# A change to a kernel

A Trainium2 kernel in raw Bass. Each change is traced through the code before it is run; then its result is given, and at the end why.

## The inputs

From the reference program:

~~~python
kernel_name = 'mk_seq_postln_d2_jaxref_r8_20d063'
~~~

The reference program's inputs, by name, type and shape:

~~~text
L0_attn_x: float32 [1, 2048, 256]
L0_attn_Wq: float32 [256, 256]
L0_attn_bq: float32 [256]
L0_attn_Wk: float32 [64, 256]
L0_attn_bk: float32 [64]
L0_attn_Wv: float32 [64, 256]
L0_attn_bv: float32 [64]
L0_attn_Wo: float32 [256, 256]
L0_attn_bo: float32 [256]
L0_ffn_gate_w: float32 [256, 768]
L0_ffn_up_w: float32 [256, 768]
L0_ffn_down_w: float32 [768, 256]
L0_ffn_gate_scale: float32 [768]
L0_ffn_up_scale: float32 [768]
L0_ffn_down_scale: float32 [256]
L1_attn_wq: float32 [256, 256]
L1_attn_wk: float32 [256, 256]
L1_attn_wv: float32 [256, 256]
L1_attn_wo: float32 [256, 256]
L1_ffn_w_gate: float32 [1024, 256]
L1_ffn_w_up: float32 [1024, 256]
L1_ffn_w_down: float32 [256, 1024]
~~~

## The kernel

This version passes the check below. Parts that the changes do not touch are left out, as marked.

~~~python
import numpy as np
import concourse.bass as bass
from concourse import mybir
from contextlib import ExitStack
FP32 = mybir.dt.float32
BF16 = mybir.dt.bfloat16
INT32 = mybir.dt.int32
ACT = mybir.ActivationFunctionType
ALU = mybir.AluOpType
AX = mybir.AxisListType
P = 128
S = 2048
D = 256
DC = D // P
NT = S // P
TB = 4
NB = NT // TB
W = TB * P
HD = 16
HEADS = 16
HG = 4
NG = HEADS // HG
# ... lines 23 to 26 left out
KV = (NG * HD, HEADS * HD)
VOFF = (HEADS * HD + KV[0], HEADS * HD + KV[1])
SWAPPED = VOFF[0] + KV[0]
WIDTHS = (SWAPPED + HEADS * HD + KV[0], 3 * HEADS * HD)
PROJ = (((0, SWAPPED, P), (P, SWAPPED + P, P), (2 * P, SWAPPED + 2 * P, KV[0])),
        tuple((P * c, None, P) for c in range(4)))
NPROJ = (len(PROJ[0]), len(PROJ[1]))
PARTS = 3
PR = PARTS * HD
SLOTS = 3
FF = (768, 1024)
FC = (FF[0] // P, FF[1] // P)
# ... lines 39 to 46 left out
KEYS_END = [max(q for q in range(NQ) if QUADS[q][1] // TB == c) for c in range(NB)]
def width(c, i):
    return min(W, P * (i + 1) - W * c)
def units_of(T):
    out = []
    for c in range(T + 1):
        for i in range(TB * T, TB * T + TB):
            n = W // width(c, i) if width(c, i) in (P, W // 2) else 1
            if i == 1:
                n = 1
            out += [(c, i, tuple(range(h, h + n))) for h in range(0, HG, n)]
    return out
TOP = NB - 1
LOW = [u for T in range(TOP) for u in units_of(T)]
HIGH = units_of(TOP)
# ... lines 62 to 64 left out
TURN_AT = {T_END[T] + 2: T for T in range(TOP)}
def cols(u):
    return width(u[0], u[1]) * len(u[2])
_ends = [NHIGH - 1 + sum(len(units_of(t)) for t in range(T + 1)) for T in range(2)]
SHIFT_AFTER = {_ends[0] + 5: 0, _ends[1] + 7: 1}
DENSE_AT = {}
for _T in range(TOP):
# ... lines 72 to 75 left out
DENSE_AT[20] = [("xT", 0, 0), ("xT", 0, 1), ("xT", 1, 0), ("xT", 1, 1)]
for _k, _q in enumerate((22, 24, 29, 32, 34, 36)):
    DENSE_AT.setdefault(_q, []).append(("round", _k))
RINGED = ("unit", "shift", "turn", "oT", "y", "xT", "down", "x2T")
SHIFT_TOP, SHIFT_TOP_LAST = 22, 19
def plan_stage(last):
    out, u, due, done = [], 0, 0, 0
    n_units, kept, pace = (NHIGH, 0, 3) if last else (len(UNITS), 4, 2)
    def fill():
        nonlocal u, done
        while u < n_units - kept and done + cols(UNITS[u]) // 2 <= due * pace // 2:
            done += cols(UNITS[u])
            out.append(("unit", u))
            if u in SHIFT_AFTER:
                out.append(("shift", SHIFT_AFTER[u]))
            u += 1
    for q in range(NQ):
        if q == 2:
            out.append(("shift", 2))
        if q == (SHIFT_TOP_LAST if last else SHIFT_TOP):
            assert u >= NHIGH
            out.append(("shift", TOP))
        for pair in range(2):
            out.append(("scores", q, pair))
            due += W - QUADS[q][2]
            fill()
        if q > 0:
            out.append(("pv", q - 1))
            due += 2 * (W - QUADS[q - 1][2])
            fill()
        if q in TURN_AT:
            out.append(("turn", TURN_AT[q]))
        if last:
            out += DENSE_AT.get(q, [])
    out.append(("pv", NQ - 1))
    if not last:
        out += [("unit", k) for k in range(u, n_units)]
        out.append(("turn", TOP))
    return out
def plan_after(L):
    out = [("sqrt", 2)]
    for T in range(NB):
        if T == 0:
            among = {0: [("turn", TOP)], 1: [("oT", TOP, 0), ("oT", TOP, 1), ("ln", 2)],
                     2: [("xT", 2, 0), ("xT", 2, 1), ("y", TOP, 0), ("y", TOP, 1)],
                     3: [("sqrt", TOP)], 4: [("ln", TOP)], 5: [("xT", TOP, 0), ("xT", TOP, 1)]}
        else:
            among = {1: [("down", T - 1, 0), ("down", T - 1, 1)], 2: [("sqrt2", T - 1)], 3: [("ln2", T - 1)]}
            if L == 0:
                among[4] = [("x2T", T - 1, 0), ("x2T", T - 1, 1)]
        for n in range(FC[L]):
            out.append(("gu", T, n))
            out += among.get(n, [])
    return out
def ringed(plan):
    return [x for x in plan if x[0] in RINGED]
STAGE = plan_stage(False)
LAST = plan_stage(True)
NE = len(ringed(STAGE))
NFIRST = len(LOW) + 2
BASE_LAST = NFIRST + NE * (NG - 1)
assert NE % len(RING) == 0
_low = []
for _k in range(len(LOW)):
# ... lines 140 to 151 stand in the diff
    return 1 + _low.index(item)
def entry_after(plan, *item):
    return 1 + ringed(plan).index(item)
def tail_entry(L, *item):
    return BASE_LAST + 1 + TAIL[L].index(item)
def high_end(c):
    return entry_after(STAGE, "unit", max(k for k in range(NHIGH) if UNITS[k][0] == c))
def block_index(n, T):
    return NB * n + T
def network_kernel(nc, x, xT_d, wqkv_d, bqk_d, bv_d, wo_d, bo_d, gate_d, up_d, down_d,
                   gs_d, us_d, ds_d, rope_d, out):
    ctx = ExitStack()
    with ctx:
        def sb(name, shape, dt=FP32):
            return ctx.enter_context(nc.sbuf_tensor(name, shape, dt))
        def sem(name):
            return ctx.enter_context(nc.semaphore(name))
        X = sb("X", [P, NT, D])
        O = sb("O", [P, NT, D])
        xT = sb("xT", [P, DC, S])
        maxbuf = sb("maxbuf", [P, 2 * 4096])
        KT1 = maxbuf[:, 0:4096].bitcast(BF16).rearrange("p (T h w) -> p T h w", T=NB, h=HG)
        QT1 = maxbuf[:, 4096:8192].bitcast(BF16).rearrange("p (T h w) -> p T h w", T=NB, h=HG)
        spvbuf = sb("spvbuf", [P, 2 * 4096])
        KT2 = spvbuf[:, 0:4096].bitcast(BF16).rearrange("p (T h w) -> p T h w", T=NB, h=HG)
        QT2 = spvbuf[:, 4096:8192].bitcast(BF16).rearrange("p (T h w) -> p T h w", T=NB, h=HG)
        PB = sb("PB", [P, 2, HG, W])
        VG = sb("VG", [P, NT, HG, 32])
        OT = sb("OT", [P, 2, W])
        wqkv = sb("wqkv", [P, DC, WIDTHS[1]])
        wo = sb("wo", [P, DC, D])
        bqk = sb("bqk", [P, 2 * NPROJ[0]])
        bv = sb("bv", [1, KV[0]])
        bo = sb("bo", [1, D])
        ones_row = sb("ones_row", [1, P])
        rope = sb("rope", [P, 2, S])
        ra = sb("ra", [P, W])
        rb = sb("rb", [P, W])
        rf = sb("rf", [P, 2, W])
        rest = sb("rest", [P, 2, W])
        parts = sb("parts", [P, SLOTS, PARTS, W], BF16)
        vrow = sb("vrow", [P, TB, KV[1]])
        sh = sb("sh", [P, 2, PARTS * HG * TB], BF16)
        shT = sb("shT", [PARTS * HG * TB, 2, P], BF16)
        pm = sb("pm", [P, NB, TB, HG, NB])
        negm = sb("negm", [P, NB, TB, HG])
        rm = sb("rm", [P, TB, HG])
        rden = sb("rden", [P, NB, TB, HG])
# ... lines 200 to 206 left out
        gs = sb("gs", [P, FC[0]])
        us = sb("us", [P, FC[0]])
        ds = sb("ds", [P, D])
        sl = sb("sl", [P, 2, W])
        yt = sb("yt", [P, 2, 2, D])
        WG = [maxbuf[:, 0:DC * FF[L]].rearrange("p (c n) -> p c n", c=DC) for L in range(2)]
        WU = [maxbuf[:, 2048:2048 + DC * FF[L]].rearrange("p (c n) -> p c n", c=DC) for L in range(2)]
        WD = [maxbuf[:, 4096:4096 + FC[L] * D].rearrange("p (c n) -> p c n", c=FC[L]) for L in range(2)]
        tmpa = maxbuf[:, 6144:6144 + 768]
        tmpb = maxbuf[:, 6144 + 768:6144 + 2 * 768]
        hid = [PB[:, :, :, :].rearrange("p a h w -> p (a h) w"),
               spvbuf[:, 4096:8192].rearrange("p (n w) -> p n w", w=W)]
        ps = ctx.enter_context(nc.psum_tensor("ps", [P, 8, W], FP32))
        ACC = 6
        q_s = [nc.dram_tensor(f"q_s{L}", [NG, HG, PR, S], BF16).ap() for L in range(2)]
        k_s = [nc.dram_tensor(f"k_s{L}", [NG, KH[L], PR, S], BF16).ap() for L in range(2)]
        v_s = [nc.dram_tensor(f"v_s{L}", [S, KV[L]], FP32).ap() for L in range(2)]
        names = ("proj_ready proj_read hi_done rest_done mid_done lo_done v_ready v_copied v_stored "
                 "ring_ready ring_read neg_max shift_step shift_done "
                 "s_ready exp_done pv_done ot_copied o_step "
                 "ln_step var_done sqrt_done ln_done var2_done sqrt2_done gu_ready silu_done hid_done ln2_done").split()
        only0 = "rope_a rope_b rope_f".split()
        sems = []
        for L in range(2):
            s = {n: sem(f"{n}{L}") for n in names + (only0 if L == 0 else [])}
            for kind in ("ak", "aq", "bk", "bq"):
                for T in range(NB):
                    s[kind, T] = sem(f"{kind}{T}_{L}")
            s["stored"] = [sem(f"stored{r}_{L}") for r in range(SLOTS)]
            s["ffw"] = sem(f"ffw{L}")
            s["wload"] = sem(f"wload{L}")
            sems.append(s)
        x_in = sem("x_in")
        xT_in = [sem(f"xT_in{T}") for T in range(NB)]
        w_in = sem("w_in")
        b_in = sem("b_in")
        rope_in = [sem(f"rope_in{T}") for T in range(NB)]
# ... lines 244 to 253 left out
        block = ctx.enter_context(nc.Block())
        def units_before(L, T, r):
            return len([u for u in range(NPROJ[L] * T) if u % SLOTS == r])
        def sp_store(sp, L, T):
            z = sems[L]
            for j, (_, _, rows) in enumerate(PROJ[L]):
                u = NPROJ[L] * T + j
                dst, c = (q_s, j) if j < DC else (k_s, j - DC)
                dst = dst[L].rearrange("g h r s -> (g h) r s")
                heads = rows // HD
                sp.wait_ge(z["lo_done"], u + 1)
                for k in range(PARTS):
                    sp.dma_start(dst[P // HD * c:P // HD * c + heads, HD * k:HD * k + HD, W * T:W * T + W],
                                 parts[0:rows, u % SLOTS, k, :]).then_inc(z["stored"][u % SLOTS], 16)
            sp.wait_ge(z["v_copied"], 2 * (T + 1))
            sp.dma_start(v_s[L][W * T:W * T + W, :].rearrange("(t p) c -> p t c", p=P), vrow[:, :, 0:KV[L]])\
                .then_inc(z["v_stored"], 16)
        def sp_stored(sp, L, T):
            z = sems[L]
            for r in range(SLOTS):
                sp.wait_ge(z["stored"][r], 16 * PARTS * units_before(L, T + 1, r))
            sp.wait_ge(z["v_stored"], 16 * (T + 1))
        def sp_max_keys(sp, L, n, T, entries=None):
# ... lines 277 to 284 left out
        def sp_max_queries(sp, L, n, T, entries=None):
# ... lines 286 to 293 left out
        def sp_spv_keys(sp, L, n, T, quads=None):
# ... lines 295 to 303 left out
        def sp_spv_queries(sp, L, n, T, quads=None):
# ... lines 305 to 309 left out
        def sp_shift(sp, L, T, entries):
            z = sems[L]
            wait_count(sp, passed_sp, z["ring_read"], entries)
# ... lines 313 to 338 left out
        def _(sp):
            for c in range(DC):
                sp.dma_start(wqkv[:, c, 0:WIDTHS[0]], wqkv_d[0][c * P:c * P + P, :]).then_inc(w_in, 16)
            sp.dma_start(bqk[:, :], bqk_d[:, :]).then_inc(w_in, 16)
            sp.dma_start(bv[:, :], bv_d[:, :]).then_inc(w_in, 16)
            for T in range(NB):
                for c in range(DC):
                    sp.dma_start(xT[:, c, W * T:W * T + W], xT_d[c * P:c * P + P, W * T:W * T + W])\
                        .then_inc(xT_in[T], 16)
                sp.dma_start(rope[:, :, W * T:W * T + W], rope_d[:, :, W * T:W * T + W]).then_inc(rope_in[T], 16)
# ... lines 349 to 354 left out
            for L in range(2):
                z = sems[L]
                sp.dma_start(wo[:, :, :], wo_d[L].rearrange("(c p) n -> p c n", p=P)).then_inc(z["wload"], 16)
                for T in range(NB):
                    sp_store(sp, L, T)
                    sp_stored(sp, L, T)
                    if L == 1 and T == 0:
                        sp.wait_ge(sems[0]["ring_ready"], tail_entry(0, "down", TOP, 1))
                    sp_max_keys(sp, L, 0, T)
                    sp_max_queries(sp, L, 0, T)
                for T in range(TOP):
                    sp_spv_keys(sp, L, 0, T)
                    sp_spv_queries(sp, L, 0, T)
                sp_spv_keys(sp, L, 0, TOP)
                if L == 0:
                    for c in range(DC):
                        sp.dma_start(wqkv[:, c, :], wqkv_d[1][c * P:c * P + P, :]).then_inc(sems[1]["wload"], 16)
                for T in range(2):
                    sp_shift(sp, L, T, first_entry("shift", T))
                with sp.Fori(0, NG - 1) as g:
                    sp_stage(sp, L, g)
                sp_spv_queries(sp, L, NG - 1, TOP, NQ * (NG - 1))
                for T in (2, TOP):
                    sp_shift(sp, L, T, BASE_LAST + entry_after(LAST, "shift", T))
                sp.wait_ge(z["ring_ready"], tail_entry(L, "unit", NHIGH - 1))
                sp.wait_ge(z["bq", TOP], BQ * NG)
# ... lines 381 to 383 left out
                if L == 0:
                    sp.wait_ge(z["ring_ready"], tail_entry(0, "y", TOP, 1))
# ... lines 386 to 390 left out
        def pool_rest(pool, L, u, rows):
            z = sems[L]
            pool.wait_ge(z["hi_done"], u + 1)
            if u >= 2:
                pool.wait_ge(z["lo_done"], u - 1)
            pool.tensor_tensor(rest[0:rows, u % 2, :], rf[0:rows, u % 2, :], parts[0:rows, u % SLOTS, 0, :],
                               ALU.subtract).then_inc(z["rest_done"], 1)
        def pool_low(pool, L, u, rows):
            z = sems[L]
            pool.wait_ge(z["mid_done"], u + 1)
            pool.tensor_tensor(parts[0:rows, u % SLOTS, 2, :], rest[0:rows, u % 2, :], parts[0:rows, u % SLOTS, 1, :],
                               ALU.subtract).then_inc(z["lo_done"], 1)
        def pool_shift(pool, L, n, T):
            z = sems[L]
            wait_count(pool, passed_pool, z["neg_max"], block_index(n, T) + 1)
            m = negm[:, T, :, :]
            def place(k):
                return sh[:, T % 2, HG * TB * k:HG * TB * k + HG * TB].rearrange("p (h t) -> p t h", t=TB)
            st = 3 * block_index(n, T) + 1
            pool.tensor_copy(place(0), m).then_inc(z["shift_step"], 1)
            wait_count(pool, passed_pool, z["shift_step"], st)
            pool.tensor_tensor(rm[:, :, :], m, place(0), ALU.subtract).then_inc(z["shift_step"], 1)
            wait_count(pool, passed_pool, z["shift_step"], st + 1)
            pool.tensor_copy(place(1), rm[:, :, :]).then_inc(z["shift_step"], 1)
            wait_count(pool, passed_pool, z["shift_step"], st + 2)
            pool.tensor_tensor(place(2), rm[:, :, :], place(1), ALU.subtract).then_inc(z["shift_done"], 1)
        @block.gpsimd
        def _(pool):
            pool.memset(ones_row[:, :], 1.0).then_inc(const_step, 1)
# ... lines 420 to 426 left out
                               pattern=[[-1, P]], channel_multiplier=1).then_inc(const_step, 1)
            pool.affine_select(out=mask_kq[:, :], in_=mask_kq[:, :], compare_op=ALU.is_ge, fill=NEG, base=0,
                               pattern=[[1, P]], channel_multiplier=-1).then_inc(const_step, 1)
            pool.wait_ge(const_step, 7)
            pool.tensor_copy(identb[:, :], ident[:, :]).then_inc(const_step, 1)
            pool.wait_ge(const_step, 8)
            pool.memset(KT2[6 * HD:6 * HD + PARTS, :, :, :].rearrange("p T h w -> p (T h w)"), 1.0).then_inc(fill_step, 1)
            pool.wait_ge(fill_step, 1)
            pool.memset(VG[:, :, :, HD:32].rearrange("p t h c -> p (t h) c"), 0.0).then_inc(fill_step, 1)
            pool.wait_ge(fill_step, 2)
            pool.memset(VG[:, :, :, HD:HD + 1].rearrange("p t h c -> p (t h) c"), 1.0).then_inc(fill_step, 1)
            for L in range(2):
                for T in range(NB):
                    for j in range(NPROJ[L]):
                        if L == 0:
                            pool_rest(pool, L, NPROJ[L] * T + j, PROJ[L][j][2])
                        if j > 0:
                            pool_low(pool, L, NPROJ[L] * T + j - 1, PROJ[L][j - 1][2])
                    pool_low(pool, L, NPROJ[L] * T + NPROJ[L] - 1, PROJ[L][-1][2])
                for T in range(TOP):
                    pool_shift(pool, L, 0, T)
                with pool.Fori(0, NG - 1) as g:
                    pool_shift(pool, L, g, TOP)
                    for T in range(TOP):
                        pool_shift(pool, L, g + 1, T)
                pool_shift(pool, L, NG - 1, TOP)
        def pe_ring(pe, L, e):
            if not (isinstance(e, int) and e < len(RING)):
                pe.wait_ge(sems[L]["ring_read"], e - len(RING) + 1)
        def pe_unit(pe, L, n, unit, before, e, bank):
            z = sems[L]
            c, i, heads = unit
            w = width(c, i)
            fresh = before is None or before[1] // TB != i // TB
# ... lines 461 to 465 left out
            diag = W * c + w == P * (i + 1)
            for k, h in enumerate(heads):
                hk = h if KH[L] > 1 else 0
                o = w * k
                last = pe.matmul(ps[:, bank, o:o + w], QT1[0:6 * HD, i // TB, h, P * (i % TB):P * (i % TB) + P],
                                 KT1[0:6 * HD, c, hk, 0:w], start=True, stop=not diag)
                if diag:
                    last = pe.matmul(ps[:, bank, o + w - P:o + w], identb[:, :], mask_qk[:, :],
                                     start=False, stop=True)
            last.then_inc(z["ring_ready"], 1)
        def pe_scores(pe, L, g, q, pair):
# ... lines 477 to 484 left out
            for h in (2 * pair, 2 * pair + 1):
                hk = h if KH[L] > 1 else 0
                diag = j >= TB * T
                last = pe.matmul(ps[:, h, off:W], KT2[0:6 * HD + PARTS, c, hk, P * (j % TB):P * (j % TB) + P],
                                 QT2[0:6 * HD + PARTS, T, h, off:W], start=True, stop=not diag)
                if diag:
                    last = pe.matmul(ps[:, h, off:off + P], identb[:, :], mask_kq[:, :], start=False, stop=True)
            last.then_inc(z["s_ready"], 1)
        def pe_pv(pe, L, g, q):
            z = sems[L]
            T, j, off = QUADS[q]
            first = j == 0
            if first:
                pe.wait_ge(z["ot_copied"], OTC_C + NB * g + T)
            pe.wait_ge(z["exp_done"], EXP_C + 2 * (NQ * g + q) + 2)
            for h in range(HG):
                hk = h if KH[L] > 1 else 0
                last = pe.matmul(ps[32 * h:32 * h + 32, ACC, off:W], VG[:, j, hk, :], PB[:, q % 2, h, off:W],
                                 start=first, stop=q == T_END[T])
            last.then_inc(z["pv_done"], 1)
        def pe_shift(pe, L, n, T, e, bank):
# ... lines 506 to 508 left out
            pe.matmul(ps[0:PARTS * HG * TB, bank, 0:P], sh[:, T % 2, :], identb[:, :], start=True, stop=True)\
                .then_inc(z["ring_ready"], 1)
        def pe_turn(pe, L, g, T, e, bank):
            z = sems[L]
            pe.wait_ge(z["ot_copied"], OTC_C + NB * g + T + 1)
            pe_ring(pe, L, e)
            for t in range(TB):
                last = pe.transpose(ps[:, bank, P * t:P * t + P], OT[:, T % 2, P * t:P * t + P], ident[:, :])
            last.then_inc(z["ring_ready"], 1)
        def pe_stage(pe, L, g, plan, base):
            e = 0
            before = None
            for item in plan:
# ... lines 522 to 524 left out
                elif what == "pv":
                    pe_pv(pe, L, g, k)
                elif what in RINGED:
                    bank = RING[(NFIRST + e) % len(RING)]
                    if what == "shift":
                        pe_shift(pe, L, g if k >= 2 else g + 1, k, base + e, bank)
                    elif what == "unit":
                        pe_unit(pe, L, g if k < NHIGH else g + 1, UNITS[k], before, base + e, bank)
                        before = UNITS[k]
                    elif what == "turn":
                        pe_turn(pe, L, g, k, base + e, bank)
# ... lines 536 to 573 stand in the diff
            e = tail_entry(L, *item) - 1
            bank = RING[e % len(RING)]
            if what == "oT":
                pe.wait_ge(z["ring_read"], tail_entry(L, "turn", T))
            elif what == "y":
                if T == 0 and k == 0:
                    pe.wait_ge(z["wload"], 16 if L == 0 else 48)
                    if L == 0:
                        pe.wait_ge(b_in, 64)
                pe.wait_ge(z["ring_read"], tail_entry(L, "oT", T, 1))
            elif what == "xT":
                pe.wait_ge(z["ln_done"], TB * (T + 1))
            elif what == "down":
                pe.wait_ge(z["hid_done"], FC[L] * (T + 1))
            elif what == "x2T":
                pe.wait_ge(z["ln2_done"], TB * (T + 1))
            pe_ring(pe, L, e)
            if what in ("oT", "xT", "x2T"):
                src = O if what == "oT" else X
                for t in range(TB):
                    last = pe.transpose(ps[:, bank, P * t:P * t + P], src[:, TB * T + t, P * k:P * k + P],
                                        ident[:, :])
            for t in (2 * k, 2 * k + 1):
                dst = ps[:, bank, D * (t % 2):D * (t % 2) + D]
                i = TB * T + t
                if what == "y":
                    for c in range(DC):
                        last = pe.matmul(dst, xT[:, c, P * i:P * i + P], wo[:, c, :],
                                         start=c == 0, stop=L == 1 and c == DC - 1)
                    if L == 0:
                        last = pe.matmul(dst, ones_row[:, :], bo[:, :], start=False, stop=True)
                elif what == "down":
                    for n in range(FC[L]):
                        last = pe.matmul(dst, hid[T % 2][:, n, P * t:P * t + P], WD[L][:, n, :],
                                         start=n == 0, stop=n == FC[L] - 1)
            last.then_inc(z["ring_ready"], 1)
        def pe_hidden(pe, L, T, n):
            z = sems[L]
            if n == 0:
                pe.wait_ge(z["ring_read"], tail_entry(L, "xT", T, 1))
# ... lines 614 to 618 left out
            k = FC[L] * T + n
            b = 2 * (k % 2)
            if k >= 2:
                pe.wait_ge(z["hid_done"], k - 1)
            for o, w in ((0, WG[L]), (1, WU[L])):
                for c in range(DC):
                    last = pe.matmul(ps[:, b + o, :], w[:, c, P * n:P * n + P], xT[:, c, W * T:W * T + W],
                                     start=c == 0, stop=c == DC - 1)
            last.then_inc(z["gu_ready"], 1)
        def pe_behind(pe, L, plan):
            for item in plan:
                if item[0] == "gu":
                    pe_hidden(pe, L, *item[1:])
                elif item[0] not in RINGED:
                    continue
                elif item[0] == "turn":
                    e = tail_entry(L, *item) - 1
                    pe_turn(pe, L, NG - 1, TOP, e, RING[e % len(RING)])
                else:
                    pe_dense(pe, L, item)
        @block.tensor
        def _(pe):
            pe.wait_ge(const_step, 8)
            pe.wait_ge(w_in, 16 * (DC + 2))
            for L in range(2):
                z = sems[L]
                pe.sem_inc(z["pv_done"], PV_C)
                if L == 1:
# ... lines 647 to 655 stand in the diff
                            pe.wait_ge(sems[0]["ring_read"], BASE_LAST + len(TAIL[0]))
                        if what == "low":
                            pe_unit(pe, L, 0, LOW[k], LOW[k - 1] if k else None, e, bank)
                        else:
                            pe_shift(pe, L, 0, k, e, bank)
                    elif what in RINGED:
                        pe_dense(pe, 0, item)
                with pe.Fori(0, NG - 1) as g:
                    pe_stage(pe, L, g, STAGE, NFIRST + NE * g)
                pe_stage(pe, L, NG - 1, LAST, BASE_LAST)
                pe_behind(pe, L, AFTER[L])
        def act_sqrt(act, L, what, T):
            z = sems[L]
            second = what == "sqrt2"
            rs = rstd[:, int(second), TB * T:TB * T + TB]
            act.wait_ge(z["var2_done" if second else "var_done"], T + 1)
            act.activation(rs, rs, ACT.Sqrt).then_inc(z["sqrt2_done" if second else "sqrt_done"], 1)
        def act_stage(act, L, g, plan, base):
            z = sems[L]
            for q in range(NQ):
                T, j, off = QUADS[q]
                for pair in range(2):
# ... lines 678 to 680 left out
                    act.activation(PB[:, q % 2, 2 * pair:2 * pair + 2, off:W], ps[:, 2 * pair:2 * pair + 2, off:W],
                                   ACT.Exp, scale=SCALE).then_inc(z["exp_done"], 1)
                if plan is LAST:
                    for item in DENSE_AT.get(q, []):
                        if item[0] == "sqrt":
                            act_sqrt(act, L, *item)
                done = [t for t in range(NB) if q == min(T_END[t] + 1, NQ - 1)]
                for t in done:
                    act.wait_ge(z["pv_done"], PV_C + NQ * g + T_END[t] + 1)
                    act.wait_ge(z["ring_ready"], base + entry_after(plan, "turn", t - 2) if t >= 2 else base)
                    act.activation(OT[:, t % 2, :], ps[:, ACC, :], ACT.Copy).then_inc(z["ot_copied"], 1)
        def act_middle(act, L, u, rows):
# ... lines 693 to 732 stand in the diff
                for item in AFTER[L]:
                    if item[0] in ("sqrt", "sqrt2"):
                        act_sqrt(act, L, *item)
                    if item[0] != "gu":
                        continue
                    T, n = item[1:]
                    k = FC[L] * T + n
                    act.wait_ge(z["gu_ready"], k + 1)
                    if k >= 2:
# ... lines 742 to 779 stand in the diff
            if T >= 2:
                dve.wait_ge(z["bq", T - 2], BQ * (n + 1))
            elif not (isinstance(n, int) and n == 0):
                dve.wait_ge(z["bq", T + 2], BQ * n)
            dve.tensor_copy(shT[:, T % 2, :], ps[0:PARTS * HG * TB, bank, 0:P]).then_inc(z["ring_read"], 1)
        def dve_unit(dve, L, unit, e, bank):
            z = sems[L]
            c, i, heads = unit
            w = width(c, i)
            dve.wait_ge(z["ring_ready"], e + 1)
            dve.tensor_reduce(pm[:, i // TB, i % TB, heads[0]:heads[-1] + 1, c],
                              ps[:, bank, 0:w * len(heads)].rearrange("p (h w) -> p h w", w=w), AX.X, ALU.max)\
                .then_inc(z["ring_read"], 1)
        def dve_neg_max(dve, L, n, T, entries):
            z = sems[L]
            dve.wait_ge(z["ring_read"], entries)
# ... lines 796 to 799 left out
        def dve_norm(dve, L, g, T, e, bank):
            z = sems[L]
            tr = ps[:, bank, :].rearrange("p (t h c) -> p t h c", t=TB, h=HG)
            dve.wait_ge(z["ring_ready"], e + 1)
            dve.reciprocal(rden[:, T, :, :], tr[:, :, :, HD]).then_inc(z["o_step"], 1)
            dve.wait_ge(z["o_step"], NB * g + T + 1)
            dve.tensor_tensor(O[:, TB * T:TB * T + TB, bass.ds(g * (HG * HD), HG * HD)]
                              .rearrange("p t (h d) -> p t h d", d=HD), tr[:, :, :, 0:HD],
                              rden[:, T, :, :, None].to_broadcast([P, TB, HG, HD]), ALU.mult).then_inc(z["ring_read"], 1)
        def dve_stage(dve, L, g, plan, base, steps):
            e = 0
            for item in plan:
                what, k = item[0:2]
                if what == "round" and L == 0:
                    round_weights(dve, k, steps)
                if what == "ln":
                    dve_layernorm(dve, L, what, k, steps)
                if what not in RINGED:
                    continue
                bank = RING[(NFIRST + e) % len(RING)]
                if what == "shift":
                    dve_shift(dve, L, g if k >= 2 else g + 1, k, base + e, bank)
                elif what == "turn":
                    dve_norm(dve, L, g, k, base + e, bank)
                elif what == "unit":
                    dve_unit(dve, L, UNITS[k], base + e, bank)
                    T = UNITS[k][1] // TB
                    if k + 1 == len(UNITS) or UNITS[k + 1][1] // TB != T:
                        dve_neg_max(dve, L, g if T == TOP else g + 1, T, base + e + 1)
                else:
                    dve_dense(dve, L, item, steps)
                e += 1
        def in_step(dve, L, steps, ins):
            steps[L] += 1
            ins.then_inc(sems[L]["ln_step"], 1)
            dve.wait_ge(sems[L]["ln_step"], steps[L])
        def dve_statistics(dve, L, T, half, second, steps):
            i = TB * T + 2 * half
            for t in (i, i + 1):
                in_step(dve, L, steps, dve.bn_stats(stats[:, t, :], X[:, t, :]))
                in_step(dve, L, steps, dve.bn_aggr(mv[:, t, :], stats[:, t, :]))
            if half == 1:
                dve.tensor_scalar(rstd[:, int(second), TB * T:TB * T + TB], mv[:, TB * T:TB * T + TB, 1], EPS, None,
                                  ALU.add).then_inc(sems[L]["var2_done" if second else "var_done"], 1)
        def dve_layernorm(dve, L, what, T, steps):
# ... lines 845 to 848 left out
            in_step(dve, L, steps, dve.reciprocal(rs[:, TB * T:TB * T + TB], rs[:, TB * T:TB * T + TB]))
            for t in range(TB * T, TB * T + TB):
                dve.tensor_scalar(X[:, t, :], X[:, t, :], mv[:, t, 0:1], rs[:, t:t + 1], ALU.subtract, ALU.mult)\
                    .then_inc(z["ln2_done" if second else "ln_done"], 1)
        def dve_dense(dve, L, item, steps):
            z = sems[L]
            what, T, k = item
            e = tail_entry(L, *item) - 1
            bank = RING[e % len(RING)]
            dve.wait_ge(z["ring_ready"], e + 1)
            if what in ("oT", "xT", "x2T"):
                dve.tensor_copy(xT[:, k, W * T:W * T + W], ps[:, bank, :]).then_inc(z["ring_read"], 1)
                return
            i = TB * T + 2 * k
            y = ps[:, bank, :].rearrange("p (t c) -> p t c", t=2)
            if what == "down" and L == 0:
                dve.tensor_tensor(yt[:, k, :, :], y, ds[:, None, :].to_broadcast([P, 2, D]), ALU.mult)\
                    .then_inc(z["ring_read"], 1)
                dve.wait_ge(z["ring_read"], e + 1)
                in_step(dve, L, steps, dve.tensor_tensor(X[:, i:i + 2, :], yt[:, k, :, :], X[:, i:i + 2, :], ALU.add))
            else:
                if L == 0 and T == 0 and k == 0:
                    dve.wait_ge(x_in, 16)
                dve.tensor_tensor(X[:, i:i + 2, :], y, X[:, i:i + 2, :], ALU.add).then_inc(z["ring_read"], 1)
                dve.wait_ge(z["ring_read"], e + 1)
            dve_statistics(dve, L, T, k, what == "down", steps)
        def dve_hidden(dve, L, T, n):
            z = sems[L]
            k = FC[L] * T + n
            if n == 0 and T >= 2:
                dve.wait_ge(z["ring_ready"], tail_entry(L, "down", T - 2, 1))
            dve.wait_ge(z["silu_done"], k + 1)
            dve.wait_ge(z["gu_ready"], k + 1)
            up = ps[:, 2 * (k % 2) + 1, :]
            if L == 0:
                dve.scalar_tensor_tensor(out=hid[T % 2][:, n, :], in0=up, scalar=us[:, n:n + 1],
                                         in1=sl[:, k % 2, :], op0=ALU.mult, op1=ALU.mult)\
                    .then_inc(z["hid_done"], 1)
            else:
                dve.tensor_tensor(hid[T % 2][:, n, :], up, sl[:, k % 2, :], ALU.mult).then_inc(z["hid_done"], 1)
        def round_weights(dve, k, steps):
            if k == 0:
                dve.wait_ge(sems[0]["ffw"], 48)
            n = DC * FF[0] // 2
# ... lines 893 to 896 left out
            def step(ins):
                in_step(dve, 0, steps, ins)
            step(dve.tensor_scalar(a.bitcast(INT32), w.bitcast(INT32), 0x7F800000, None, ALU.bitwise_and))
            step(dve.tensor_scalar(a, a, 2.0 ** -6, 1.5 * 2.0 ** 20, ALU.max, ALU.mult))
            step(dve.tensor_tensor(b, w, a, ALU.add))
            step(dve.tensor_tensor(w, b, a, ALU.subtract))
            step(dve.tensor_tensor(b, w, w, ALU.mult))
            step(dve.tensor_scalar(a, b, 448.0 ** 2, 3.0e38, ALU.is_gt, ALU.mult))
            step(dve.tensor_tensor(b, a, a, ALU.mult))
            step(dve.tensor_tensor(b, b, b, ALU.subtract))
            step(dve.tensor_tensor(w, w, b, ALU.add))
            if k == 5:
                dve.sem_inc(quant_done, 1)
        @block.vector
        def _(dve):
            steps = [0, 0]
            for L in range(2):
# ... lines 914 to 922 stand in the diff
                            dve_shift(dve, L, 0, k, e, bank)
                            continue
                        dve_unit(dve, L, LOW[k], e, bank)
                        T = LOW[k][1] // TB
                        if k + 1 == len(LOW) or LOW[k + 1][1] // TB != T:
                            dve_neg_max(dve, L, 0, T, e + 1)
                    elif what == "ln2":
                        dve_layernorm(dve, 0, what, k, steps)
                    elif what in RINGED:
                        dve_dense(dve, 0, item, steps)
                with dve.Fori(0, NG - 1) as g:
                    dve_stage(dve, L, g, STAGE, NFIRST + NE * g, steps)
                dve_stage(dve, L, NG - 1, LAST, BASE_LAST, steps)
                for item in AFTER[L]:
                    if item[0] == "gu":
                        dve_hidden(dve, L, *item[1:])
                    elif item[0] == "turn":
                        e = tail_entry(L, *item) - 1
                        dve_norm(dve, L, NG - 1, TOP, e, RING[e % len(RING)])
                    elif item[0] in RINGED:
                        dve_dense(dve, L, item, steps)
                    elif item[0] in ("ln", "ln2"):
                        dve_layernorm(dve, L, *item, steps)
def _rope_table():
# ... lines 947 to 949 left out
    rows = np.stack([np.repeat(cos, 2, axis=1).T, np.stack([-sin, sin], axis=-1).reshape(S, HD).T], axis=1)
    return np.tile(rows, (P // HD, 1, 1)).astype(np.float32)
def _swapped(a):
    return a.reshape(a.shape[0], -1, 2)[:, :, ::-1].reshape(a.shape)
def _biases(bq, bk):
    rows = np.concatenate([bq, bk])[None, :]
    out = np.zeros((2 * NPROJ[0], P), np.float32)
    for o, r in enumerate((rows[0], _swapped(rows)[0])):
        for j, (first, _, n) in enumerate(PROJ[0]):
            out[NPROJ[0] * o + j, 0:n] = r[first:first + n]
    return out.T
def kernel(**inputs):
# ... lines 962 to 965 left out
    host = {
        "x": i["L0_attn_x"][0],
        "xT": i["L0_attn_x"][0].T,
# ... lines 969 to 971 left out
        "bqk": _biases(i["L0_attn_bq"], i["L0_attn_bk"]),
        "bv": i["L0_attn_bv"][None, :],
# ... lines 974 to 982 left out
        "gs": i["L0_ffn_gate_scale"].reshape(FC[0], P).T,
        "us": i["L0_ffn_up_scale"].reshape(FC[0], P).T,
        "ds": i["L0_ffn_down_scale"][None, :],
        "rope": _rope_table(),
# ... lines 987 to 994 left out
    network_kernel(nc, t["x"], t["xT"], (t["wqkv0"], t["wqkv1"]), t["bqk"], t["bv"], (t["wo0"], t["wo1"]), t["bo"],
                   (t["gate0"], t["gate1"]), (t["up0"], t["up1"]), (t["down0"], t["down1"]), t["gs"], t["us"],
                   t["ds"], t["rope"], out[0])
    r = _run(nc, [arrays], core_ids=[0])
    return r.results[0]["out_0_dram"]
~~~

## The check

Each version is built for the chip and then run in the instruction-level simulator with its race detector on. The run must end, and the outputs must be finite and agree with the reference within bounds. A version can fail by a data race, a semaphore race, a deadlock, NaN or inf, wrong values, a read of memory that it has not written, or a refusal by the build. The simulator fills memory that was never written with NaN and refuses most reads of bytes that still belong to an earlier tile.

## Change 1, to the kernel above

~~~diff
--- before.py
+++ after.py
@@ -140,12 +140,22 @@
     _low.append(("low", _k))
     if _k + NHIGH in SHIFT_AFTER:
         _low.append(("shift", SHIFT_AFTER[_k + NHIGH]))
-_l0 = len(units_of(0))
+_cuts = [_low.index(("low", sum(len(units_of(t)) for t in range(T)))) for T in range(TOP)] + [len(_low)]
+_lows = [_low[_cuts[T]:_cuts[T + 1]] for T in range(TOP)]
 _end = [("down", TOP, 0), ("down", TOP, 1)]
 _norm = [("sqrt2", TOP), ("ln2", TOP)]
 _next = _norm + [("x2T", TOP, 0), ("x2T", TOP, 1)]
-FIRST = ([("rows", 0), ("rows", 1), ("rows", 2)] + _low[:_l0] + [("rows", TOP)] + _low[_l0:],
-         [("rows", 0)] + _end + [("rows", 1)] + _next + [("rows", 2)] + _low[:_l0] + [("rows", TOP)] + _low[_l0:])
+def spread(steps, among):
+    out = []
+    for k, step in enumerate(steps):
+        out.append(step)
+        out += among[len(among) * k // len(steps):len(among) * (k + 1) // len(steps)]
+    return out
+def plan_first(L):
+    block = [[("proj", T, j) for j in range(NPROJ[L])] + [("values", T, half) for half in range(2)] for T in range(NB)]
+    return (block[0] + (_end if L == 1 else []) + block[1] + (_next if L == 1 else []) +
+            spread(block[2], _lows[0]) + spread(block[3], _lows[1]) + _lows[2])
+FIRST = (plan_first(0), plan_first(1))
 AFTER = (plan_after(0), plan_after(1) + _end + _norm)
 TAIL = tuple(ringed(LAST + AFTER[L] + (_end + _next if L == 0 else [])) for L in range(2))
 def first_entry(*item):
@@ -536,38 +546,40 @@
                     else:
                         pe_dense(pe, L, item)
                     e += 1
-        def pe_project(pe, L, T):
-            z = sems[L]
-            if L == 0:
-                pe.wait_ge(xT_in[T], 16 * DC)
-            else:
-                pe.wait_ge(sems[0]["ring_read"], tail_entry(0, "x2T", T, 1))
-                if T == 0:
-                    pe.wait_ge(sems[0]["hid_done"], FC[0] * NB)
-            for j, (first, swapped, rows) in enumerate(PROJ[L]):
-                u = NPROJ[L] * T + j
-                slots = (2, 4)[L]
-                if u >= slots:
-                    pe.wait_ge(z["proj_read"], u - slots + 1)
-                b = u % slots * (4 // slots)
-                for o, col in ((0, first), (1, swapped)):
-                    if col is not None:
-                        for c in range(DC):
-                            last = pe.matmul(ps[0:rows, b + o, :], wqkv[:, c, col:col + rows],
-                                             xT[:, c, W * T:W * T + W], start=c == 0, stop=c == DC - 1)
-                last.then_inc(z["proj_ready"], 1)
-            for half in range(2):
-                if 2 * T + half >= 1:
-                    pe.wait_ge(z["v_copied"], 2 * T + half)
-                for t in range(2):
-                    i = TB * T + 2 * half + t
-                    dst = ps[:, ACC, KV[L] * t:KV[L] * t + KV[L]]
+        def pe_project(pe, L, T, j):
+            z = sems[L]
+            first, swapped, rows = PROJ[L][j]
+            if j == 0:
+                if L == 0:
+                    pe.wait_ge(xT_in[T], 16 * DC)
+                else:
+                    pe.wait_ge(sems[0]["ring_read"], tail_entry(0, "x2T", T, 1))
+                    if T == 0:
+                        pe.wait_ge(sems[0]["hid_done"], FC[0] * NB)
+            u = NPROJ[L] * T + j
+            slots = (2, 4)[L]
+            if u >= slots:
+                pe.wait_ge(z["proj_read"], u - slots + 1)
+            b = u % slots * (4 // slots)
+            for o, col in ((0, first), (1, swapped)):
+                if col is not None:
                     for c in range(DC):
-                        last = pe.matmul(dst, xT[:, c, P * i:P * i + P], wqkv[:, c, VOFF[L]:VOFF[L] + KV[L]],
-                                         start=c == 0, stop=L == 1 and c == DC - 1)
-                    if L == 0:
-                        last = pe.matmul(dst, ones_row[:, :], bv[:, :], start=False, stop=True)
-                last.then_inc(z["v_ready"], 1)
+                        last = pe.matmul(ps[0:rows, b + o, :], wqkv[:, c, col:col + rows],
+                                         xT[:, c, W * T:W * T + W], start=c == 0, stop=c == DC - 1)
+            last.then_inc(z["proj_ready"], 1)
+        def pe_values(pe, L, T, half):
+            z = sems[L]
+            if 2 * T + half >= 1:
+                pe.wait_ge(z["v_copied"], 2 * T + half)
+            for t in range(2):
+                i = TB * T + 2 * half + t
+                dst = ps[:, ACC, KV[L] * t:KV[L] * t + KV[L]]
+                for c in range(DC):
+                    last = pe.matmul(dst, xT[:, c, P * i:P * i + P], wqkv[:, c, VOFF[L]:VOFF[L] + KV[L]],
+                                     start=c == 0, stop=L == 1 and c == DC - 1)
+                if L == 0:
+                    last = pe.matmul(dst, ones_row[:, :], bv[:, :], start=False, stop=True)
+            last.then_inc(z["v_ready"], 1)
         def pe_dense(pe, L, item):
             z = sems[L]
             what, T, k = item
@@ -647,9 +659,11 @@
                     pe.wait_ge(z["wload"], 16 * DC)
                 for item in FIRST[L]:
                     what, k = item[0:2]
-                    if what == "rows":
-                        pe_project(pe, L, k)
-                    elif item in _low:
+                    if what == "proj":
+                        pe_project(pe, L, k, item[2])
+                    elif what == "values":
+                        pe_values(pe, L, k, item[2])
+                    elif what in ("low", "shift"):
                         e = first_entry(*item) - 1
                         bank = RING[e % len(RING)]
                         if L == 1 and e == 0:
@@ -693,40 +707,44 @@
             z = sems[L]
             act.wait_ge(z["rest_done" if L == 0 else "proj_read"], u + 1)
             act.activation(parts[0:rows, u % SLOTS, 1, :], rest[0:rows, u % 2, :], ACT.Copy).then_inc(z["mid_done"], 1)
-        def act_project(act, L, T):
-            z = sems[L]
-            for j, (_, _, rows) in enumerate(PROJ[L]):
-                u = NPROJ[L] * T + j
-                if L == 0:
-                    act.wait_ge(z["rope_f"], u + 1)
-                    src = rf[0:rows, u % 2, :]
-                else:
-                    act.wait_ge(z["proj_ready"], u + 1)
-                    src = ps[0:rows, u % 4, :]
-                if u >= SLOTS:
-                    act.wait_ge(z["stored"][u % SLOTS], 16 * PARTS * (u // SLOTS))
-                act.activation(parts[0:rows, u % SLOTS, 0, :], src, ACT.Copy).then_inc(z["hi_done"], 1)
-                if j > 0:
-                    act_middle(act, L, u - 1, PROJ[L][j - 1][2])
-            act_middle(act, L, u, rows)
-            if T > 0:
+        def act_project(act, L, T, j):
+            z = sems[L]
+            rows = PROJ[L][j][2]
+            u = NPROJ[L] * T + j
+            if L == 0:
+                act.wait_ge(z["rope_f"], u + 1)
+                src = rf[0:rows, u % 2, :]
+            else:
+                act.wait_ge(z["proj_ready"], u + 1)
+                src = ps[0:rows, u % 4, :]
+            if u >= SLOTS:
+                act.wait_ge(z["stored"][u % SLOTS], 16 * PARTS * (u // SLOTS))
+            act.activation(parts[0:rows, u % SLOTS, 0, :], src, ACT.Copy).then_inc(z["hi_done"], 1)
+            if j > 0:
+                act_middle(act, L, u - 1, PROJ[L][j - 1][2])
+        def act_values(act, L, T, half):
+            z = sems[L]
+            if half == 0 and T > 0:
                 act.wait_ge(z["v_stored"], 16 * T)
-            for half in range(2):
-                act.wait_ge(z["v_ready"], 2 * T + half + 1)
-                act.activation(vrow[:, 2 * half:2 * half + 2, 0:KV[L]],
-                               ps[:, ACC, 0:2 * KV[L]].rearrange("p (t c) -> p t c", t=2), ACT.Copy)\
-                    .then_inc(z["v_copied"], 1)
+            act.wait_ge(z["v_ready"], 2 * T + half + 1)
+            act.activation(vrow[:, 2 * half:2 * half + 2, 0:KV[L]],
+                           ps[:, ACC, 0:2 * KV[L]].rearrange("p (t c) -> p t c", t=2), ACT.Copy)\
+                .then_inc(z["v_copied"], 1)
+            if half == 0:
+                act_middle(act, L, NPROJ[L] * (T + 1) - 1, PROJ[L][-1][2])
         @block.scalar
         def _(act):
             for L in range(2):
                 z = sems[L]
                 act.sem_inc(z["exp_done"], EXP_C)
                 act.sem_inc(z["ot_copied"], OTC_C)
-                for what, k, *_ in FIRST[L]:
-                    if what == "rows":
-                        act_project(act, L, k)
-                    elif what == "sqrt2":
-                        act_sqrt(act, 0, what, k)
+                for item in FIRST[L]:
+                    if item[0] == "proj":
+                        act_project(act, L, *item[1:])
+                    elif item[0] == "values":
+                        act_values(act, L, *item[1:])
+                    elif item[0] == "sqrt2":
+                        act_sqrt(act, 0, *item)
                 with act.Fori(0, NG - 1) as g:
                     act_stage(act, L, g, STAGE, NFIRST + NE * g)
                 act_stage(act, L, NG - 1, LAST, BASE_LAST)
@@ -742,38 +760,37 @@
                         act.wait_ge(z["hid_done"], k - 1)
                     act.activation(sl[:, k % 2, :], ps[:, 2 * (k % 2), :], ACT.Silu,
                                    scale=gs[:, n:n + 1] if L == 0 else 1.0).then_inc(z["silu_done"], 1)
-        def dve_project(dve, L, T):
-            z = sems[L]
-            for j, (_, _, rows) in enumerate(PROJ[L]):
-                u = NPROJ[L] * T + j
-                dve.wait_ge(z["proj_ready"], u + 1)
-                if L == 1:
-                    dve.wait_ge(z["hi_done"], u + 1)
-                    if u >= 2:
-                        dve.wait_ge(z["lo_done"], u - 1)
-                    dve.tensor_tensor(rest[0:rows, u % 2, :], ps[0:rows, u % 4, :], parts[0:rows, u % SLOTS, 0, :],
-                                      ALU.subtract).then_inc(z["proj_read"], 1)
-                    continue
-                if j == 0:
-                    dve.wait_ge(rope_in[T], 16)
-                if j == 0 and T == 0:
+        def dve_project(dve, L, T, j):
+            z = sems[L]
+            rows = PROJ[L][j][2]
+            u = NPROJ[L] * T + j
+            dve.wait_ge(z["proj_ready"], u + 1)
+            if L == 1:
+                dve.wait_ge(z["hi_done"], u + 1)
+                if u >= 2:
+                    dve.wait_ge(z["lo_done"], u - 1)
+                dve.tensor_tensor(rest[0:rows, u % 2, :], ps[0:rows, u % 4, :], parts[0:rows, u % SLOTS, 0, :],
+                                  ALU.subtract).then_inc(z["proj_read"], 1)
+                return
+            if j == 0:
+                dve.wait_ge(rope_in[T], 16)
+                if T == 0:
                     dve.wait_ge(w_in, 16 * (DC + 2))
-                if u >= 1:
-                    dve.wait_ge(z["rope_f"], u)
-                b = 2 * (u % 2)
-                dve.scalar_tensor_tensor(out=ra[0:rows, :], in0=ps[0:rows, b, :], scalar=bqk[0:rows, j:j + 1],
-                                         in1=rope[0:rows, 0, W * T:W * T + W], op0=ALU.add, op1=ALU.mult)\
-                    .then_inc(z["rope_a"], 1)
-                dve.scalar_tensor_tensor(out=rb[0:rows, :], in0=ps[0:rows, b + 1, :],
-                                         scalar=bqk[0:rows, NPROJ[0] + j:NPROJ[0] + j + 1],
-                                         in1=rope[0:rows, 1, W * T:W * T + W], op0=ALU.add, op1=ALU.mult)\
-                    .then_inc(z["proj_read"], 1)
-                dve.wait_ge(z["rope_a"], u + 1)
-                dve.wait_ge(z["proj_read"], u + 1)
-                if u >= 2:
-                    dve.wait_ge(z["rest_done"], u - 1)
-                dve.tensor_tensor(rf[0:rows, u % 2, :], ra[0:rows, :], rb[0:rows, :], ALU.add)\
-                    .then_inc(z["rope_f"], 1)
+            if u >= 1:
+                dve.wait_ge(z["rope_f"], u)
+            b = 2 * (u % 2)
+            dve.scalar_tensor_tensor(out=ra[0:rows, :], in0=ps[0:rows, b, :], scalar=bqk[0:rows, j:j + 1],
+                                     in1=rope[0:rows, 0, W * T:W * T + W], op0=ALU.add, op1=ALU.mult)\
+                .then_inc(z["rope_a"], 1)
+            dve.scalar_tensor_tensor(out=rb[0:rows, :], in0=ps[0:rows, b + 1, :],
+                                     scalar=bqk[0:rows, NPROJ[0] + j:NPROJ[0] + j + 1],
+                                     in1=rope[0:rows, 1, W * T:W * T + W], op0=ALU.add, op1=ALU.mult)\
+                .then_inc(z["proj_read"], 1)
+            dve.wait_ge(z["rope_a"], u + 1)
+            dve.wait_ge(z["proj_read"], u + 1)
+            if u >= 2:
+                dve.wait_ge(z["rest_done"], u - 1)
+            dve.tensor_tensor(rf[0:rows, u % 2, :], ra[0:rows, :], rb[0:rows, :], ALU.add).then_inc(z["rope_f"], 1)
         def dve_shift(dve, L, n, T, e, bank):
             z = sems[L]
             dve.wait_ge(z["ring_ready"], e + 1)
@@ -914,9 +931,9 @@
                 z = sems[L]
                 for item in FIRST[L]:
                     what, k = item[0:2]
-                    if what == "rows":
-                        dve_project(dve, L, k)
-                    elif item in _low:
+                    if what == "proj":
+                        dve_project(dve, L, k, item[2])
+                    elif what in ("low", "shift"):
                         e = first_entry(*item) - 1
                         bank = RING[e % len(RING)]
                         if what == "shift":
~~~

### Trace

1. The hunks, in order.
 - Plan: `FIRST` was whole `rows` blocks. It becomes per-step `("proj", T, j)` and `("values", T, half)` items. `_lows[0]` is spread through block 2, `_lows[1]` through block 3, and `_lows[2]` comes last.
 - PE: `pe_project` is split into `pe_project(…, j)` (banks 0 to 3, `proj_read`, `proj_ready`) and `pe_values` (bank `ACC`, `v_copied`, `v_ready`).
 - PE dispatch: `proj`, `values`, and `what in ("low", "shift")` in place of `item in _low`.
 - ACT: `act_project` is split the same way. The last unit's `act_middle` moves behind the first `act_values` half (`mid_done`, `v_copied`, `v_stored`).
 - DVE: `dve_project` takes one `j`, and its dispatch follows.
 - No hunk touches SP or the Pool block.

2. Ring numbering. `first_entry` is `1 + _low.index(item)`. `_cuts` splits `_low` at the first unit of each T, and the slices are concatenated in order. `spread` emits `among[len*k//n : len*(k+1)//n]`, which partitions the list without gaps. Ring entries therefore still run 0, 1, 2, … on both PE and DVE.

3. PE bank reuse in projection. In layer 0, unit u uses `b = u % 2 * 2`, and u=2 waits `proj_read >= 1`. In layer 1, u=4 waits `proj_read >= 1` and uses bank 0. These waits moved with their code. The xT wait sits under `j == 0`, and `values` items come after `proj` items of the same T, so PE has already met it.

4. ACT's moved `act_middle`. Units per block in layer 0 number `NPROJ[0] = 3`. For T=0, j=1 runs middle of u=0 and j=2 runs middle of u=1. `act_values(0, 0)` then runs middle of `3*1 - 1 = 2`, with `PROJ[0][-1][2]` rows. All three are covered once, in order, so `mid_done` counts still match `pool_low`'s `u + 1`. It now follows the wait on `v_ready >= 2T + 1`, so the block's last `lo_done` depends on `pe_values(T, 0)`.

5. Does that new dependence close a cycle inside a block? `pe_values(T, 0)` waits `v_copied >= 2T`, met by the previous block's two halves. `act_values(T, 0)` waits `v_stored >= 16 T`. SP's store of block T-1 needs `v_copied >= 2T` and the earlier `lo_done` counts, all of earlier blocks. No cycle arises from this alone.

6. Block 2 with `_lows[0]`. Block 0's keys and queries are loaded by SP after `sp_stored(sp, L, 0)`, which needs only block 0's units and values. The T=0 units stand behind `proj(2, 0)` on PE, and blocks 0 and 1 are already issued whole by then. The T=0 slice holds no shift, since the first shift key is `_ends[0] + 5`, past the end of T=0. Its units depend only on SP and the ring.

7. Block 3 with `_lows[1]`: what does this slice hold? For T=1, c=0, rows i=4..7 all have width 512, so n=1 and there are 4 units each: 16. For c=1, widths are 128, 256, 384, 512, giving 1+2+4+4 = 11. That is 27 units. `_ends[0]` is the index of the last T=0 unit (NHIGH - 1 + count), so `_ends[0] + 5` is the fifth T=1 unit. `("shift", 0)` is thus placed at index 5 of `_lows[1]`, whose length is 28. Shift 1 follows seven units past the end of T=1, in `_lows[2]`.

8. Where does that index land in layer 0? `block[3]` has 5 steps: proj 0, 1, 2 and values 0, 1. After step 0 comes `among[0:28//5]` = indices 0..4. After step 1 comes `among[5:56//5]` = indices 5..10. So PE's order is `proj(3,0)`, five units, `proj(3,1)`, `("shift", 0)`, five units, `proj(3,2)`, and so on. The old plan put the whole of `("rows", TOP)` ahead of everything after `units_of(0)`, so shift 0 came after all of block 3.

9. Who feeds shift 0? `pe_shift` multiplies `sh[:, T % 2, :]`, written by `pool_shift`, which ends with `.then_inc(z["shift_done"], 1)`. The opening lines of `pe_shift` are left out. PE must be held there by Pool's write, or it would read `sh` unwritten, as nothing else printed orders the two engines.

10. When does Pool run that shift? Its program is unchanged: `for T in range(NB)` runs all `pool_rest` and `pool_low` items, block 3 included, and only then `for T in range(TOP): pool_shift(pool, L, 0, T)`. Pool's last `pool_rest` in layer 0 is u = 3*3+2 = 11, which waits `hi_done >= 12`. The Trainium skill's PSUM page says the GpSimdE queue is strict FIFO, and its GPSIMD page allows only overlap of cores, so Pool cannot step past a semaphore wait to a later shift.

11. Following `hi_done >= 12` back: ACT's `act_project(0, 3, 2)` waits `rope_f >= 12`. DVE produces the twelfth in `dve_project(0, 3, 2)`, after `proj_ready >= 12`. PE gives the twelfth `proj_ready` in `proj(3,2)`, which stands behind `("shift", 0)` in PE's stream. The cycle is PE shift 0 → Pool `shift_done` → Pool u=11 → ACT → DVE → PE `proj(3,2)`.

12. Could DVE get around it? DVE follows the same `FIRST`. `dve_shift` waits `ring_ready >= e + 1` and stands ahead of `dve_project(0, 3, 2)`, so DVE is stopped there too. The ACT list holds no shift, but ACT waits on `rope_f`. TensorE's partial reordering of weight loads does not carry matmuls past one another.

13. Layer 1 for completeness: 6 steps, so `28//6 = 4` and `56//6 = 9`. Indices 4..8 follow `proj(3,1)`, with shift 0 again ahead of `proj(3,2)`. The same cycle would arise, though layer 0 stops first.

14. Weighing. The splits of the helpers keep their waits and counts. The interleaving puts shift 0 ahead of the last projection of block 3 on PE, while Pool still puts every shift behind that projection. That cycle holds on every schedule and is met in layer 0 before any output. The one unseen part is the hold at the head of `pe_shift`; without it the failure would be an unordered or unwritten read of `sh`. The forecast is a deadlock.

Verdict before the run: it deadlocks (chance of passing: 3 in 100).

### Result

The version deadlocked.

~~~text
DeadlockException: Deadlock detected!
simulate(): machine quiescent with 11 timeline(s) still parked — deadlock:
  Core 0: PE waits for PL, PL waits for ACT, ACT waits for DVE, DVE waits for PE.
  The program has branches, so an instruction said to be still to come may never run.
  Core 0: PE is stuck at I-1652 (EventSemaphore, just before kernel.py:519): shift_done0 (Sem113) is 0 and must be >= 1. PL I-1169 (TensorTensor, kernel.py:426) would add 1, but comes 11 instructions after I-1152, where PL is stuck; 7 more instructions would add to it.
  Core 0: PL is stuck at I-1152 (EventSemaphore, just before kernel.py:406): hi_done0 (Sem102) is 11 and must be >= 12. ACT I-7880 (Activation, kernel.py:722) would add 1, but comes 1 instruction after I-7879, where ACT is stuck.
  Core 0: ACT is stuck at I-7879 (EventSemaphore, just before kernel.py:722): rope_f0 (Sem131) is 11 and must be >= 12. DVE I-9859 (TensorTensor, kernel.py:793) would add 1, but comes 10 instructions after I-9841, where DVE is stuck.
  Core 0: DVE is stuck at I-9841 (
~~~

## Trying a fix

Steps 8 to 11 found it: shift_done0 at 0 is PE's ("shift", 0) ahead of proj(3,2); hi_done0 and rope_f0, both 11 of 12, are unit 11. Pool must shift before block 3, once block 2 has carried the whole T=0 slice.

~~~diff
--- before.py
+++ after.py
@@ -448,4 +448,6 @@
             for L in range(2):
                 for T in range(NB):
+                    if T == TOP:
+                        pool_shift(pool, L, 0, 0)
                     for j in range(NPROJ[L]):
                         if L == 0:
@@ -454,5 +456,5 @@
                             pool_low(pool, L, NPROJ[L] * T + j - 1, PROJ[L][j - 1][2])
                     pool_low(pool, L, NPROJ[L] * T + NPROJ[L] - 1, PROJ[L][-1][2])
-                for T in range(TOP):
+                for T in range(1, TOP):
                     pool_shift(pool, L, 0, T)
                 with pool.Fori(0, NG - 1) as g:
~~~

Pool now waits for neg_max 1 after finishing block 2. Every T=0 unit precedes proj(3,0) on PE and DVE, so that wait needs nothing from Pool's block 3, in either layer. Shift 1 follows block 3 everywhere. Each shift still runs once and in order, so its counts hold. The remaining risk is in the left-out waits of the unit, maximum and load helpers, or a later fault hidden by the early stop. Chance of passing: 88 in 100.

The patched version passed the check.

The run confirms that the early `pool_shift` ends the reported deadlock in layer 0 and that none is left in layer 1; it was not run on a chip. The patch cures the fault and keeps the interleaving. In the cause, "Pool must shift before block 3" is too strong: any place after the T=0 slice and before `pool_rest` of unit 11 would do in layer 0. The placement adds one ordering: Pool starts no block 3 work until shift 0 is issued.

## Why change 1 failed

The rule comes from the code and the message: the in-order lists of the engines and the waits between them must together form no cycle. The lists may differ where no cycle results, as Pool's does in the patched version. The change put shift 0 ahead of `proj(3,2)` on PE and DVE, while Pool kept it behind `pool_rest` of unit 11. Before the change `("rows", TOP)` stood ahead of the shift in the shared plan, so Pool's separate loop, all projections and then all shifts, agreed with it. On a chip the same in-order streams would wait for ever (not run).

The trace in hindsight. Steps 8 to 11 decided it and hold. Step 9 rested on left-out lines at the head of `pe_shift`; the message settles that PE waits there for Pool. Step 13's "same cycle" is loose: in layer 1 Pool has no `pool_rest` and would wait in `pool_low` for `mid_done`, and ACT would wait for PE's `proj_ready` directly, so that cycle would not pass through DVE; it was not run. The patched version has neither cycle, since Pool's shift 0 now stands ahead of block 3 in both layers.

To carry over. When a plan list that several engines follow is interleaved more finely, compare the new order with every engine that runs the same items from its own separate loop, here Pool and SP, and chase each cross-engine wait round for a cycle.
